# A change to a kernel

A Trainium2 kernel in Tile for eight cores. Each change is traced through the code before it is run; then its result is given, and at the end why.

## The inputs

From the reference program:

~~~python
kernel_name = 'mk_vit_tower_cls_d1_tok_img1024_r4_2f946e'
~~~

The reference program's inputs, by name, type and shape, before any split over the cores:

~~~text
x: bfloat16 [64, 3, 96, 96]
cls_tok: bfloat16 [1, 1, 256]
L0_tok_W: bfloat16 [768, 256]
L0_tok_b: bfloat16 [256]
L0_attn_norm1_w: bfloat16 [256]
L0_attn_norm1_b: bfloat16 [256]
L0_attn_wq: bfloat16 [256, 256]
L0_attn_bq: bfloat16 [256]
L0_attn_wk: bfloat16 [256, 256]
L0_attn_bk: bfloat16 [256]
L0_attn_wv: bfloat16 [256, 256]
L0_attn_bv: bfloat16 [256]
L0_attn_wg: bfloat16 [256, 256]
L0_attn_bg: bfloat16 [256]
L0_attn_wo: bfloat16 [256, 256]
L0_attn_bo: bfloat16 [256]
L0_attn_gn_w: bfloat16 [256]
L0_attn_gn_b: bfloat16 [256]
L0_attn_norm2_w: bfloat16 [256]
L0_attn_norm2_b: bfloat16 [256]
L0_attn_w_in: bfloat16 [256, 1364]
L0_attn_b_in: bfloat16 [1364]
L0_attn_w_out: bfloat16 [682, 256]
L0_attn_b_out: bfloat16 [256]
L0_ffn_gate_w: bfloat16 [64, 256]
L0_ffn_gate_bias: bfloat16 [64]
L0_ffn_eg_w: bfloat16 [64, 128, 256]
L0_ffn_eu_w: bfloat16 [64, 128, 256]
L0_ffn_ed_w: bfloat16 [64, 256, 128]
L0_ffn_sg_w: bfloat16 [256, 256]
L0_ffn_su_w: bfloat16 [256, 256]
L0_ffn_sd_w: bfloat16 [256, 256]
~~~

## The kernel

This version passes the check below.

~~~python
import numpy as np
from concourse import bass, mybir
BF, F16, F32 = mybir.dt.bfloat16, mybir.dt.float16, mybir.dt.float32
ACT = mybir.ActivationFunctionType
ALU = mybir.AluOpType
AX = mybir.AxisListType
EPS = 1e-5
TILES = [(0, 111), (111, 111), (222, 74)]
FCH = [(j * 128, min(128, 682 - j * 128)) for j in range(6)]
T = 296
def input_shard_spec():
    return {"x": (("core_a", "core_b", "hbm"), None, None, None)}
def _consts():
    import ml_dtypes
    ident = np.eye(128, dtype=np.float32)
    gamma = 1.0 - 2.0 ** (-5.0 - np.arange(16))
    tok = np.arange(111)
    img, pos = tok // 37, tok % 37
    diff = pos[None, :] - pos[:, None]
    ok = (img[None, :] == img[:, None]) & (diff >= 0)
    D = np.zeros((128, 4, 2, 2, 111), np.float32)
    for r in range(4):
        for ch in range(2):
            for par in range(2):
                h = ch * 8 + r * 2 + par
                D[:111, r, ch, par, :] = np.where(ok, 0.25 * gamma[h] ** np.maximum(diff, 0), 0.0)
    ind = np.zeros((2, 111), np.float32)
    ind[0, pos == 0] = 1.0
    ind[1, pos != 0] = 1.0
    par = np.zeros((128, 2), np.float32)
    p = np.arange(128)
    par[(p // 16) % 2 == 0, 0] = 1.0
    par[(p // 16) % 2 == 1, 1] = 1.0
    bf = ml_dtypes.bfloat16
    return dict(identb=ident.astype(bf), identh=ident.astype(np.float16), identf=ident,
                D=D.reshape(128, -1).astype(np.float16), ind=ind.astype(bf), par=par)
def kernel(tc, ins, outs):
    nc = tc.nc
    out = outs[0]
    C = {k: nc.inline_tensor(v, name="cst_" + k) for k, v in _consts().items()}
    w = {k.replace("L0_attn_", "").replace("L0_ffn_", "").replace("L0_", ""): v for k, v in ins.items()}
    from contextlib import ExitStack
    with ExitStack() as es:
        cp = es.enter_context(tc.tile_pool(name="const", bufs=1))
        sp = es.enter_context(tc.tile_pool(name="work", bufs=1))
        def load(eng, shape, src, name, dt=BF):
            t = cp.tile(shape, dt, name=name)
            eng.dma_start(out=t[:], in_=src)
            return t
        xs = cp.tile([96, 3, 8, 96], BF, name="xs")
        xv = w["x"].rearrange("b c (g py) w -> c b g (py w)", py=8)
        for c in range(3):
            nc.sync.dma_start(out=xs[:, c].rearrange("p py w -> p (py w)"), in_=xv[c])
        identb = load(nc.scalar, [128, 128], C["identb"][:, :], "identb")
        identh = load(nc.scalar, [128, 128], C["identh"][:, :], "identh", F16)
        identf = load(nc.scalar, [128, 128], C["identf"][:, :], "identf", F32)
        tokw = load(nc.scalar, [128, 6, 256], w["tok_W"].rearrange("(k p) e -> p k e", p=128), "tokw")
        ind = load(nc.scalar, [2, 111], C["ind"][:, :], "ind")
        par = load(nc.scalar, [128, 2], C["par"][:, :], "par", F32)
        clsb = cp.tile([2, 256], BF, name="clsb")
        nc.scalar.dma_start(out=clsb[0:1, :], in_=w["cls_tok"].rearrange("a b e -> (a b) e"))
        nc.scalar.dma_start(out=clsb[1:2, :], in_=w["tok_b"][None, :])
        vecs = cp.tile([32, 128], BF, name="vecs")
        nc.gpsimd.memset(vecs[:], 0.0)
        VI = {}
        row = 0
        for k in ["norm1_w", "norm1_b", "norm2_w", "norm2_b", "bq", "bk", "bg", "gn_w", "gn_b"]:
            nc.gpsimd.dma_start(out=vecs[row:row + 2, :], in_=w[k].rearrange("(a p) -> a p", p=128))
            VI[k] = row
            row += 2
        for k, off in (("bu", 0), ("bgg", 682)):
            nc.gpsimd.dma_start(out=vecs[row:row + 5, :], in_=w["b_in"][off:off + 640].rearrange("(a p) -> a p", p=128))
            nc.gpsimd.dma_start(out=vecs[row + 5:row + 6, 0:42], in_=w["b_in"][off + 640:off + 682][None, :])
            VI[k] = row
            row += 6
        rows = cp.tile([1, 3, 256], BF, name="rows")
        for i, k in enumerate(["bv", "bo", "b_out"]):
            nc.gpsimd.dma_start(out=rows[:, i, :], in_=w[k][None, :])
        W = {}
        for k in ["wq", "wk", "wv", "wg"]:
            W[k] = load(nc.sync, [128, 2, 256], w[k].rearrange("(k p) e -> p k e", p=128), k)
        Dm = load(nc.sync, [128, 4, 444], C["D"][:, :].rearrange("p (r f) -> p r f", r=4), "Dm", F16)
        W["wo"] = load(nc.sync, [128, 2, 256], w["wo"].rearrange("(k p) e -> p k e", p=128), "wo")
        w_in = load(nc.sync, [128, 2, 1364], w["w_in"].rearrange("(k p) e -> p k e", p=128), "w_in")
        w_out = cp.tile([128, 6, 256], BF, name="w_out")
        nc.sync.dma_start(out=w_out[:, 0:5, :], in_=w["w_out"][0:640, :].rearrange("(k p) e -> p k e", p=128))
        nc.sync.dma_start(out=w_out[0:42, 5, :], in_=w["w_out"][640:682, :])
        gw = load(nc.sync, [64, 256], w["gate_w"][:, :], "gw")
        gbias = cp.tile([128, 64], BF, name="gbias")
        nc.sync.dma_start(out=gbias[:], in_=w["gate_bias"][None, :].broadcast_to([128, 64]))
        gb32 = cp.tile([128, 64], F32, name="gb32")
        nc.gpsimd.tensor_scalar(gb32[:], gbias[:], 0.5, None, op0=ALU.add)
        epst = cp.tile([128, 2], F32, name="epst")
        nc.vector.memset(epst[:, 0:1], EPS)
        nc.vector.memset(epst[:, 1:2], EPS * EPS)
        onesr = cp.tile([1, 128], BF, name="onesr")
        nc.gpsimd.memset(onesr[:], 1.0)
        with tc.tile_pool(name="ps1", bufs=2, space=bass.MemoryType.PSUM) as ps, \
                tc.tile_pool(name="psa", bufs=1, space=bass.MemoryType.PSUM) as psa, \
                tc.tile_pool(name="wk", bufs=3) as wk:
            vps = ps.tile([128, 32], BF, tag="tr")
            nc.tensor.transpose(vps[:], vecs[:], identb[0:32, 0:32])
            vec = cp.tile([128, 32], F32, name="vec")
            nc.vector.tensor_copy(vec[:], vps[:])
            V = lambda k, j=0: vec[:, VI[k] + j:VI[k] + j + 1]
            gps = ps.tile([128, 2, 64], BF, tag="tr")
            for ch in range(2):
                nc.tensor.transpose(gps[:, ch, :], gw[:, ch * 128:(ch + 1) * 128], identb[0:64, 0:64])
            gT = cp.tile([128, 2, 64], BF, name="gT")
            nc.vector.tensor_copy(gT[:], gps[:])
            wvc = cp.tile([128, 2, 256], F16, name="wvc")
            mwv = cp.tile([128, 32], F32, name="mwv")
            nc.vector.tensor_reduce(mwv[:], W["wv"][:].rearrange("p k (h d) -> p (k h) d", d=16), AX.X, ALU.add)
            nc.vector.scalar_tensor_tensor(
                wvc[:].rearrange("p k (h d) -> p (k h) d", d=16), mwv[:].unsqueeze(2).broadcast_to([128, 32, 16]), -1.0 / 16,
                W["wv"][:].rearrange("p k (h d) -> p (k h) d", d=16), op0=ALU.mult, op1=ALU.add)
            bvc = cp.tile([1, 256], F16, name="bvc")
            mbv = cp.tile([1, 16], F32, name="mbv")
            bvv = rows[:, 0, :].rearrange("p (h d) -> p h d", d=16)
            nc.vector.tensor_reduce(mbv[:], bvv, AX.X, ALU.add)
            nc.vector.scalar_tensor_tensor(bvc[:].rearrange("p (h d) -> p h d", d=16), mbv[:].unsqueeze(2).broadcast_to([1, 16, 16]),
                                           -1.0 / 16, bvv, op0=ALU.mult, op1=ALU.add)
            pT = sp.tile([128, 6, 8, 37], BF, name="pT")
            nc.gpsimd.memset(pT[:, :, :, 0:1], 0.0)
            xr = sp.tile([96, 3, 6, 8, 16], BF, name="xr")
            for c in range(3):
                src = xs[:, c].rearrange("p py (gw px) -> p gw py px", px=16)
                (nc.vector.tensor_copy, nc.scalar.copy, nc.gpsimd.tensor_copy)[c](xr[:, c], src)
            for c in range(3):
                pp = ps.tile([128, 6, 96], BF, tag="tr")
                for g in range(6):
                    nc.tensor.transpose(pp[:, g, :], xr[:, c, g].rearrange("p py px -> p (py px)"), identb[0:96, 0:96])
                for half in range(2):
                    dst = pT[:, c * 2 + half, :, 1:37].rearrange("p b (gh gw) -> p gw b gh", gw=6)
                    src = pp[:].rearrange("p gw (b gh ph) -> p ph gw b gh", b=8, gh=6)[:, half]
                    (nc.vector.tensor_copy if half else nc.scalar.copy)(dst, src)
            def stats(src, n, tag):
                st = wk.tile([128, 6], F32, tag="st")
                mv = wk.tile([128, 2], F32, tag="mv" + tag)
                rs = wk.tile([128, 1], F32, tag="rs" + tag)
                nc.vector.bn_stats(st[:n], src)
                nc.vector.bn_aggr(mv[:n], st[:n])
                nc.scalar.activation(rs[:n], mv[:n, 1:2], ACT.Sqrt, bias=epst[:n, 0:1])
                nc.vector.reciprocal(rs[:n], rs[:n])
                return mv, rs
            hs, x0, xnT = [], [], sp.tile([128, 2, T], F16, name="xnT")
            def transpose_affine(z, n, t0, dst, kw, kb):
                tp = ps.tile([128, 2, 112], F16, tag="tr")
                for ch in range(2):
                    nc.tensor.transpose(tp[:, ch, :n], z[:n, ch * 128:(ch + 1) * 128], identh[0:n, 0:n])
                if kw is None:
                    nc.vector.tensor_copy(dst[:, :, t0:t0 + n], tp[:, :, :n])
                    return
                nc.scalar.activation(dst[:, 0, t0:t0 + n], tp[:, 0, :n], ACT.Identity, bias=V(kb, 0), scale=V(kw, 0))
                nc.vector.tensor_scalar(dst[:, 1, t0:t0 + n], tp[:, 1, :n], V(kw, 1), V(kb, 1), op0=ALU.mult, op1=ALU.add)
            for i, (t0, n) in enumerate(TILES):
                hp = ps.tile([128, 256], F32, tag="mm")
                pv = pT[:].rearrange("p k b t -> p k (b t)")
                nc.tensor.matmul(hp[:n], ind[:, :n], clsb[:], start=True, stop=False)
                for kc in range(6):
                    nc.tensor.matmul(hp[:n], pv[:, kc, t0:t0 + n], tokw[:, kc, :], start=False, stop=kc == 5)
                mv, rs = stats(hp[:n], n, "a")
                h = sp.tile([128, 256], F32, name=f"h{i}")
                nc.scalar.copy(h[:n], hp[:n])
                xx = sp.tile([128, 256], F32, name=f"x0{i}")
                nc.vector.tensor_scalar(xx[:n], hp[:n], mv[:n, 0:1], rs[:n], op0=ALU.subtract, op1=ALU.mult)
                v2 = wk.tile([128, 1], F32, tag="v2")
                nc.scalar.activation(v2[:n], mv[:n, 1:2], ACT.Sqrt, bias=epst[:n, 1:2], scale=1.0 + EPS)
                nc.vector.reciprocal(v2[:n], v2[:n])
                z = wk.tile([128, 256], F16, tag="z")
                nc.vector.tensor_scalar(z[:n], hp[:n], mv[:n, 0:1], v2[:n], op0=ALU.subtract, op1=ALU.mult)
                hs.append(h)
                x0.append(xx)
                transpose_affine(z, n, t0, xnT, "norm1_w", "norm1_b")
            qT = sp.tile([128, 2, T], F16, name="qT")
            kT = [sp.tile([128, 2, T], F16, name=f"kT{j}") for j in range(2)]
            gate = sp.tile([128, 2, T], F16, name="gate")
            gateb = sp.tile([128, 2, T], F16, name="gateb")
            for ch in range(2):
                m = slice(ch * 128, ch * 128 + 128)
                q = ps.tile([128, T], F32, tag="mm")
                for k in range(2):
                    nc.tensor.matmul(q[:], W["wq"][:, k, m], xnT[:, k, :], start=k == 0, stop=k == 1)
                nc.scalar.activation(qT[:, ch, :], q[:], ACT.Identity, bias=V("bq", ch))
                kk = ps.tile([128, T], F32, tag="mm")
                for k in range(2):
                    nc.tensor.matmul(kk[:], W["wk"][:, k, m], xnT[:, k, :], start=k == 0, stop=k == 1)
                for j in range(2):
                    nc.vector.tensor_scalar(kT[j][:, ch, :], kk[:], V("bk", ch), par[:, j:j + 1], op0=ALU.add, op1=ALU.mult)
            vs = []
            for i, (t0, n) in enumerate(TILES):
                vp = ps.tile([128, 256], F32, tag="mm")
                nc.tensor.matmul(vp[:n], onesr[:, :n], bvc[:], start=True, stop=False)
                for k in range(2):
                    nc.tensor.matmul(vp[:n], xnT[:, k, t0:t0 + n], wvc[:, k, :], start=False, stop=k == 1)
                v = sp.tile([128, 256], F16, name=f"v{i}")
                nc.scalar.copy(v[:n], vp[:n])
                vs.append(v)
            for ch in range(2):
                m = slice(ch * 128, ch * 128 + 128)
                gp = ps.tile([128, T], F32, tag="mm")
                for k in range(2):
                    nc.tensor.matmul(gp[:], W["wg"][:, k, m], xnT[:, k, :], start=k == 0, stop=k == 1)
                nc.scalar.activation(gate[:, ch, :], gp[:], ACT.Silu, bias=V("bg", ch))
                nc.gpsimd.tensor_scalar(gateb[:, ch, :], gate[:, ch, :], V("gn_b", ch), None, op0=ALU.mult)
            x2T = sp.tile([128, 2, T], F16, name="x2T")
            r1 = []
            for i, (t0, n) in enumerate(TILES):
                sT = wk.tile([128, 4, 4, 111], F16, tag="sT")
                for r in range(4):
                    sps = psa.tile([128, 4, 111], F32, tag=f"s{r}")
                    for ch in range(2):
                        for j in range(2):
                            nc.tensor.matmul(sps[:n, ch * 2 + j, :n], kT[j][r * 32:r * 32 + 32, ch, t0:t0 + n],
                                             qT[r * 32:r * 32 + 32, ch, t0:t0 + n], start=True, stop=True)
                    nc.vector.tensor_tensor(sT[:n, r, :, :n], sps[:n, :, :n],
                                            Dm[:n, r, :].rearrange("p (a q) -> p a q", a=4)[:, :, :n], op=ALU.mult)
                rp = ps.tile([128, 256], F32, tag="mm")
                for hd in range(16):
                    ch, r, j = hd // 8, (hd % 8) // 2, hd % 2
                    nc.tensor.matmul(rp[:n, hd * 16:hd * 16 + 16], sT[:n, r, ch * 2 + j, :n], vs[i][:n, hd * 16:hd * 16 + 16],
                                     start=True, stop=True)
                sq = wk.tile([128, 256], F32, tag="sq")
                nc.scalar.activation(sq[:n], rp[:n], ACT.Square, scale=0.25)
                var = wk.tile([128, 16], F32, tag="var")
                nc.vector.tensor_reduce(var[:n], sq[:n].rearrange("p (h d) -> p h d", d=16), AX.X, ALU.add)
                nc.scalar.activation(var[:n], var[:n], ACT.Sqrt, bias=epst[:n, 0:1])
                nc.vector.reciprocal(var[:n], var[:n])
                gn = wk.tile([128, 256], F16, tag="z")
                nc.vector.tensor_tensor(gn[:n].rearrange("p (h d) -> p h d", d=16), rp[:n].rearrange("p (h d) -> p h d", d=16),
                                        var[:n].unsqueeze(2).broadcast_to([n, 16, 16]), op=ALU.mult)
                tp = ps.tile([128, 2, 112], F16, tag="tr")
                mT = wk.tile([128, 2, 111], F16, tag="mT")
                for ch in range(2):
                    nc.tensor.transpose(tp[:, ch, :n], gn[:n, ch * 128:(ch + 1) * 128], identh[0:n, 0:n])
                    nc.vector.scalar_tensor_tensor(mT[:, ch, :n], tp[:, ch, :n], V("gn_w", ch), gate[:, ch, t0:t0 + n],
                                                   op0=ALU.mult, op1=ALU.mult)
                ap_ = ps.tile([128, 256], F32, tag="mm")
                nc.tensor.matmul(ap_[:n], onesr[:, :n], rows[:, 1, :], start=True, stop=False)
                for ch in range(2):
                    nc.tensor.matmul(ap_[:n], gateb[:, ch, t0:t0 + n], W["wo"][:, ch, :], start=False, stop=False)
                for ch in range(2):
                    nc.tensor.matmul(ap_[:n], mT[:, ch, :n], W["wo"][:, ch, :], start=False, stop=ch == 1)
                x1 = wk.tile([128, 256], F32, tag="x1")
                nc.vector.tensor_tensor(x1[:n], ap_[:n], x0[i][:n], op=ALU.add)
                rr = sp.tile([128, 256], F32, name=f"r1{i}")
                nc.gpsimd.tensor_tensor(rr[:n], x1[:n], hs[i][:n], op=ALU.add)
                r1.append(rr)
                mv, rs = stats(x1[:n], n, "b")
                z = wk.tile([128, 256], F16, tag="z")
                nc.vector.tensor_scalar(z[:n], x1[:n], mv[:n, 0:1], rs[:n], op0=ALU.subtract, op1=ALU.mult)
                transpose_affine(z, n, t0, x2T, "norm2_w", "norm2_b")
        h2 = [sp.tile([128, 256], F32, name=f"h2{i}") for i in range(3)]
        xT = sp.tile([128, 2, T], F16, name="xT")
        combT = sp.tile([64, T], F16, name="combT")
        with tc.tile_pool(name="psf", bufs=2, space=bass.MemoryType.PSUM) as pf, \
                tc.tile_pool(name="pso", bufs=1, space=bass.MemoryType.PSUM) as po, \
                tc.tile_pool(name="wf", bufs=3) as wf:
            ops = [po.tile([128, 256], F32, name=f"o{i}") for i in range(3)]
            for i, (t0, n) in enumerate(TILES):
                nc.tensor.matmul(ops[i][:n], onesr[:, :n], rows[:, 2, :], start=True, stop=False)
            for j, (f0, fn) in enumerate(FCH):
                up = pf.tile([128, T], F32, tag="u")
                gp = pf.tile([128, T], F32, tag="g")
                for k in range(2):
                    nc.tensor.matmul(up[:fn], w_in[:, k, f0:f0 + fn], x2T[:, k, :], start=k == 0, stop=k == 1)
                for k in range(2):
                    nc.tensor.matmul(gp[:fn], w_in[:, k, 682 + f0:682 + f0 + fn], x2T[:, k, :], start=k == 0, stop=k == 1)
                s = wf.tile([128, T], F16, tag="s")
                nc.scalar.activation(s[:fn], up[:fn], ACT.Silu, bias=V("bu", j)[:fn])
                f = wf.tile([128, T], F16, tag="f")
                nc.vector.scalar_tensor_tensor(f[:fn], gp[:fn], V("bgg", j)[:fn], s[:fn], op0=ALU.add, op1=ALU.mult)
                for i, (t0, n) in enumerate(TILES):
                    nc.tensor.matmul(ops[i][:n], f[:fn, t0:t0 + n], w_out[:fn, j, :], start=False, stop=j == 5)
            for i, (t0, n) in enumerate(TILES):
                nc.vector.tensor_tensor(h2[i][:n], ops[i][:n], r1[i][:n], op=ALU.add)
                st = wf.tile([128, 6], F32, tag="st")
                mv = wf.tile([128, 2], F32, tag="mv")
                rs = wf.tile([128, 1], F32, tag="rs")
                nc.vector.bn_stats(st[:n], h2[i][:n])
                nc.vector.bn_aggr(mv[:n], st[:n])
                nc.scalar.activation(rs[:n], mv[:n, 1:2], ACT.Sqrt, bias=epst[:n, 0:1])
                nc.vector.reciprocal(rs[:n], rs[:n])
                z = wf.tile([128, 256], F16, tag="z")
                nc.vector.tensor_scalar(z[:n], h2[i][:n], mv[:n, 0:1], rs[:n], op0=ALU.subtract, op1=ALU.mult)
                tp = pf.tile([128, 2, 112], F16, tag="u")
                for ch in range(2):
                    nc.tensor.transpose(tp[:, ch, :n], z[:n, ch * 128:(ch + 1) * 128], identh[0:n, 0:n])
                nc.scalar.copy(xT[:, :, t0:t0 + n], tp[:, :, :n])
                lp = pf.tile([128, 64], F32, tag="g")
                for ch in range(2):
                    nc.tensor.matmul(lp[:n], xT[:, ch, t0:t0 + n], gT[:, ch, :], start=ch == 0, stop=ch == 1)
                sc = wf.tile([128, 64], F32, tag="sc")
                nc.scalar.activation(sc[:n], lp[:n], ACT.Tanh, scale=0.5)
                nc.vector.scalar_tensor_tensor(sc[:n], sc[:n], 0.5, gb32[:n], op0=ALU.mult, op1=ALU.add)
                gs = wf.tile([128, 8], F32, tag="gs")
                nc.vector.tensor_reduce(gs[:n], sc[:n].rearrange("p (g e) -> p g e", e=8), AX.X, ALU.max)
                m8 = wf.tile([128, 8], F32, tag="m8")
                nc.vector.max(m8[:n], gs[:n])
                nc.vector.tensor_scalar(gs[:n], gs[:n], m8[:n, 3:4], None, op0=ALU.is_ge)
                nc.vector.tensor_tensor(sc[:n].rearrange("p (g e) -> p g e", e=8), sc[:n].rearrange("p (g e) -> p g e", e=8),
                                        gs[:n].unsqueeze(2).broadcast_to([n, 8, 8]), op=ALU.mult)
                t8 = wf.tile([128, 8], F32, tag="t8")
                nc.vector.max(t8[:n], sc[:n])
                sm = wf.tile([128, 1], F32, tag="sm")
                nc.vector.tensor_reduce(sm[:n], t8[:n, 0:6], AX.X, ALU.add)
                nc.vector.tensor_scalar(sm[:n], sm[:n], 1e-8, None, op0=ALU.add)
                nc.vector.reciprocal(sm[:n], sm[:n])
                cw = wf.tile([128, 64], F32, tag="cw")
                nc.vector.tensor_scalar(cw[:n], sc[:n], sm[:n], None, op0=ALU.mult)
                comb = wf.tile([128, 64], F16, tag="comb")
                nc.vector.scalar_tensor_tensor(comb[:n], sc[:n], t8[:n, 5:6], cw[:n], op0=ALU.is_ge, op1=ALU.mult)
                ctp = pf.tile([64, 112], F16, tag="g")
                nc.tensor.transpose(ctp[:, :n], comb[:n, :], identh[0:n, 0:n])
                nc.scalar.copy(combT[:, t0:t0 + n], ctp[:, :n])
        fin = sp.tile([128, 3, 256], BF, name="fin")
        nc.gpsimd.memset(fin[:], 0.0)
        combB = sp.tile([128, 64, T], F16, name="combB")
        with tc.tile_pool(name="pb", bufs=4, space=bass.MemoryType.PSUM) as pb:
            for e in range(64):
                cb = pb.tile([128, T], F32, tag="cb")
                nc.tensor.matmul(cb[:], identh[0:64, e:e + 1].broadcast_to([64, 128]), combT[:], start=True, stop=True)
                if e % 2:
                    nc.vector.tensor_copy(combB[:, e, :], cb[:])
                else:
                    nc.scalar.copy(combB[:, e, :], cb[:])
        with tc.tile_pool(name="pm", bufs=2, space=bass.MemoryType.PSUM) as pm, \
                tc.tile_pool(name="py", bufs=1, space=bass.MemoryType.PSUM) as py, \
                tc.tile_pool(name="wm", bufs=3) as wm:
            yp = [py.tile([128, 256], F32, name=f"y{i}") for i in range(3)]
            for e in range(66):
                wn = wm.tile([128, 3, 256], BF, tag="wn")
                if e < 64:
                    nc.sync.dma_start(out=wn[:, 0, :], in_=w["eg_w"][e])
                    nc.sync.dma_start(out=wn[:, 1, :], in_=w["eu_w"][e])
                    nc.sync.dma_start(out=wn[:, 2, :].rearrange("p (k i) -> p k i", k=2), in_=w["ed_w"][e].rearrange("(k p) i -> p k i", p=128))
                else:
                    c = e - 64
                    nc.sync.dma_start(out=wn[:, 0, :], in_=w["sg_w"][c * 128:c * 128 + 128, :])
                    nc.sync.dma_start(out=wn[:, 1, :], in_=w["su_w"][c * 128:c * 128 + 128, :])
                    nc.sync.dma_start(out=wn[:, 2, :].rearrange("p (k i) -> p k i", k=2),
                                      in_=w["sd_w"][:, c * 128:c * 128 + 128].rearrange("(k p) i -> p k i", p=128))
                wp = py.tile([128, 6, 128], BF, tag="wp")
                for b in range(6):
                    nc.tensor.transpose(wp[:, b, :], wn[:].rearrange("p a f -> p (a f)")[:, b * 128:b * 128 + 128], identb[:])
                wt = wm.tile([128, 6, 128], BF, tag="wt")
                nc.vector.tensor_copy(wt[:, 0:3], wp[:, 0:3])
                nc.scalar.copy(wt[:, 3:6], wp[:, 3:6])
                gp = pm.tile([128, T], F32, tag="g")
                up = pm.tile([128, T], F32, tag="u")
                for k in range(2):
                    nc.tensor.matmul(gp[:], wt[:, k, :], xT[:, k, :], start=k == 0, stop=k == 1)
                for k in range(2):
                    nc.tensor.matmul(up[:], wt[:, 2 + k, :], xT[:, k, :], start=k == 0, stop=k == 1)
                s = wm.tile([128, T], F16, tag="s")
                nc.scalar.activation(s[:], gp[:], ACT.Silu)
                mm = wm.tile([128, T], F16, tag="mm")
                if e < 64:
                    uc = wm.tile([128, T], F16, tag="uc")
                    nc.vector.tensor_tensor(uc[:], up[:], combB[:, e, :], op=ALU.mult)
                    nc.vector.tensor_tensor(mm[:], uc[:], s[:], op=ALU.mult)
                else:
                    nc.vector.tensor_tensor(mm[:], up[:], s[:], op=ALU.mult)
                wd = wt[:, 4:6, :].rearrange("p k h -> p (k h)")
                for i, (t0, n) in enumerate(TILES):
                    nc.tensor.matmul(yp[i][:n], mm[:, t0:t0 + n], wd, start=e == 0, stop=e == 65)
            for i, (t0, n) in enumerate(TILES):
                nc.vector.tensor_tensor(fin[:n, i, :], yp[i][:n], h2[i][:n], op=ALU.add)
        every = sp.tile([128, 8, 768], BF, name="every")
        with tc.collective(replica_groups=[list(range(8))], shared_outs=[every[:]], sems=1) as cc:
            (recv,) = cc.sems
            cc.remote_dma_broadcast_einops(every[:], fin[:].rearrange("p t d -> p (t d)"), remote_sem=recv, repeat="R p f -> S p R f")
            cc.wait_inc(recv, 16, acquire=[every[:]])
        ov = out.rearrange("(r i) n d -> (i n) r d", r=8)
        for i, (t0, n) in enumerate(TILES):
            (nc.sync, nc.scalar, nc.gpsimd)[i].dma_start(out=ov[t0:t0 + n], in_=every[:n, :, i * 256:(i + 1) * 256])
~~~

## The check

Each version is built for the chip and then run in the instruction-level simulator with its race detector on. The run must end, and the outputs must be finite and agree with the reference within bounds. A version can fail by a data race, a semaphore race, a deadlock, NaN or inf, wrong values, a read of memory that it has not written, or a refusal by the build. The simulator fills memory that was never written with NaN and refuses most reads of bytes that still belong to an earlier tile. Tile gives a tile its slot at its first write; tiles of one tag take their slots in the order in which the code first writes them, while other ready work may be reordered; a deadlock over slots is found when the kernel is built.

## Change 1, to the kernel above

~~~diff
--- before.py
+++ after.py
@@ -5,11 +5,13 @@
 ALU = mybir.AluOpType
 AX = mybir.AxisListType
 EPS = 1e-5
-TILES = [(0, 111), (111, 111), (222, 74)]
+TILES = [(0, 111), (112, 111), (224, 74)]
 FCH = [(j * 128, min(128, 682 - j * 128)) for j in range(6)]
-T = 296
+T = 298
 def input_shard_spec():
-    return {"x": (("core_a", "core_b", "hbm"), None, None, None)}
+    ax = ("core_a", "core_b", "hbm")
+    return {"x": (ax, None, None, None), "L0_ffn_eg_w": (ax, None, None), "L0_ffn_eu_w": (ax, None, None),
+            "L0_ffn_ed_w": (ax, None, None)}
 def _consts():
     import ml_dtypes
     ident = np.eye(128, dtype=np.float32)
@@ -32,8 +34,11 @@
     par[(p // 16) % 2 == 0, 0] = 1.0
     par[(p // 16) % 2 == 1, 1] = 1.0
     bf = ml_dtypes.bfloat16
-    return dict(identb=ident.astype(bf), identh=ident.astype(np.float16), identf=ident,
-                D=D.reshape(128, -1).astype(np.float16), ind=ind.astype(bf), par=par)
+    e64 = np.arange(64, dtype=np.float32)
+    lists = np.concatenate([(e64[:, None] < e64[None, :]).astype(np.float32), np.ones((64, 64), np.float32), e64[:, None]], 1)
+    iot = np.concatenate([np.tile(e64[None, :], (64, 1)), e64[:, None]], 1)
+    return dict(identb=ident.astype(bf), identh=ident.astype(np.float16),
+                D=D.reshape(128, -1).astype(np.float16), ind=ind.astype(bf), par=par, lists=lists.astype(bf), iot=iot)
 def kernel(tc, ins, outs):
     nc = tc.nc
     out = outs[0]
@@ -53,7 +58,6 @@
             nc.sync.dma_start(out=xs[:, c].rearrange("p py w -> p (py w)"), in_=xv[c])
         identb = load(nc.scalar, [128, 128], C["identb"][:, :], "identb")
         identh = load(nc.scalar, [128, 128], C["identh"][:, :], "identh", F16)
-        identf = load(nc.scalar, [128, 128], C["identf"][:, :], "identf", F32)
         tokw = load(nc.scalar, [128, 6, 256], w["tok_W"].rearrange("(k p) e -> p k e", p=128), "tokw")
         ind = load(nc.scalar, [2, 111], C["ind"][:, :], "ind")
         par = load(nc.scalar, [128, 2], C["par"][:, :], "par", F32)
@@ -88,6 +92,18 @@
         gw = load(nc.sync, [64, 256], w["gate_w"][:, :], "gw")
         gbias = cp.tile([128, 64], BF, name="gbias")
         nc.sync.dma_start(out=gbias[:], in_=w["gate_bias"][None, :].broadcast_to([128, 64]))
+        lists = load(nc.sync, [64, 129], C["lists"][:, :], "lists")
+        iot = load(nc.sync, [64, 65], C["iot"][:, :], "iot", F32)
+        wsn = cp.tile([128, 2, 3, 256], BF, name="wsn")
+        nc.sync.dma_start(out=wsn[:, :, 0, :], in_=w["sg_w"].rearrange("(c p) h -> p c h", p=128))
+        nc.sync.dma_start(out=wsn[:, :, 1, :], in_=w["su_w"].rearrange("(c p) h -> p c h", p=128))
+        for c in range(2):
+            nc.sync.dma_start(out=wsn[:, c, 2, :].rearrange("p (k i) -> p k i", k=2),
+                              in_=w["sd_w"][:, c * 128:c * 128 + 128].rearrange("(p k) i -> p k i", k=2))
+        wen = cp.tile([128, 8, 3, 256], BF, name="wen", tag="big")
+        nc.sync.dma_start(out=wen[:, :, 0, :], in_=w["eg_w"].rearrange("l i h -> i l h"))
+        nc.sync.dma_start(out=wen[:, :, 1, :], in_=w["eu_w"].rearrange("l i h -> i l h"))
+        nc.sync.dma_start(out=wen[:, :, 2, :], in_=w["ed_w"].rearrange("l (p k) i -> p l (k i)", k=2))
         gb32 = cp.tile([128, 64], F32, name="gb32")
         nc.gpsimd.tensor_scalar(gb32[:], gbias[:], 0.5, None, op0=ALU.add)
         epst = cp.tile([128, 2], F32, name="epst")
@@ -95,15 +111,16 @@
         nc.vector.memset(epst[:, 1:2], EPS * EPS)
         onesr = cp.tile([1, 128], BF, name="onesr")
         nc.gpsimd.memset(onesr[:], 1.0)
-        with tc.tile_pool(name="ps1", bufs=2, space=bass.MemoryType.PSUM) as ps, \
-                tc.tile_pool(name="psa", bufs=1, space=bass.MemoryType.PSUM) as psa, \
-                tc.tile_pool(name="wk", bufs=3) as wk:
-            vps = ps.tile([128, 32], BF, tag="tr")
+        with tc.tile_pool(name="psA", bufs=2, space=bass.MemoryType.PSUM) as pab, \
+                tc.tile_pool(name="psS", bufs=1, space=bass.MemoryType.PSUM) as psS, \
+                tc.tile_pool(name="wk", bufs=2) as wk:
+            ps = psa = pf = po = pab
+            vps = ps.tile([128, 32], BF, tag="A", name="pA")
             nc.tensor.transpose(vps[:], vecs[:], identb[0:32, 0:32])
             vec = cp.tile([128, 32], F32, name="vec")
             nc.vector.tensor_copy(vec[:], vps[:])
             V = lambda k, j=0: vec[:, VI[k] + j:VI[k] + j + 1]
-            gps = ps.tile([128, 2, 64], BF, tag="tr")
+            gps = ps.tile([128, 2, 64], BF, tag="A", name="pA")
             for ch in range(2):
                 nc.tensor.transpose(gps[:, ch, :], gw[:, ch * 128:(ch + 1) * 128], identb[0:64, 0:64])
             gT = cp.tile([128, 2, 64], BF, name="gT")
@@ -127,7 +144,7 @@
                 src = xs[:, c].rearrange("p py (gw px) -> p gw py px", px=16)
                 (nc.vector.tensor_copy, nc.scalar.copy, nc.gpsimd.tensor_copy)[c](xr[:, c], src)
             for c in range(3):
-                pp = ps.tile([128, 6, 96], BF, tag="tr")
+                pp = ps.tile([128, 6, 96], BF, tag="A", name="pA")
                 for g in range(6):
                     nc.tensor.transpose(pp[:, g, :], xr[:, c, g].rearrange("p py px -> p (py px)"), identb[0:96, 0:96])
                 for half in range(2):
@@ -143,9 +160,14 @@
                 nc.scalar.activation(rs[:n], mv[:n, 1:2], ACT.Sqrt, bias=epst[:n, 0:1])
                 nc.vector.reciprocal(rs[:n], rs[:n])
                 return mv, rs
+            def padded(name):
+                t = sp.tile([128, 2, T], F16, name=name)
+                nc.gpsimd.memset(t[:, :, 111:112], 0.0)
+                nc.gpsimd.memset(t[:, :, 223:224], 0.0)
+                return t
             hs, x0, xnT = [], [], sp.tile([128, 2, T], F16, name="xnT")
             def transpose_affine(z, n, t0, dst, kw, kb):
-                tp = ps.tile([128, 2, 112], F16, tag="tr")
+                tp = ps.tile([128, 2, 112], F16, tag="A", name="pA")
                 for ch in range(2):
                     nc.tensor.transpose(tp[:, ch, :n], z[:n, ch * 128:(ch + 1) * 128], identh[0:n, 0:n])
                 if kw is None:
@@ -154,15 +176,15 @@
                 nc.scalar.activation(dst[:, 0, t0:t0 + n], tp[:, 0, :n], ACT.Identity, bias=V(kb, 0), scale=V(kw, 0))
                 nc.vector.tensor_scalar(dst[:, 1, t0:t0 + n], tp[:, 1, :n], V(kw, 1), V(kb, 1), op0=ALU.mult, op1=ALU.add)
             for i, (t0, n) in enumerate(TILES):
-                hp = ps.tile([128, 256], F32, tag="mm")
+                hp = ps.tile([128, 256], F32, tag="B", name="pB")
                 pv = pT[:].rearrange("p k b t -> p k (b t)")
                 nc.tensor.matmul(hp[:n], ind[:, :n], clsb[:], start=True, stop=False)
                 for kc in range(6):
-                    nc.tensor.matmul(hp[:n], pv[:, kc, t0:t0 + n], tokw[:, kc, :], start=False, stop=kc == 5)
+                    nc.tensor.matmul(hp[:n], pv[:, kc, i * 111:i * 111 + n], tokw[:, kc, :], start=False, stop=kc == 5)
                 mv, rs = stats(hp[:n], n, "a")
                 h = sp.tile([128, 256], F32, name=f"h{i}")
                 nc.scalar.copy(h[:n], hp[:n])
-                xx = sp.tile([128, 256], F32, name=f"x0{i}")
+                xx = sp.tile([128, 256], F32, name=f"x0{i}", tag=f"x0{i}")
                 nc.vector.tensor_scalar(xx[:n], hp[:n], mv[:n, 0:1], rs[:n], op0=ALU.subtract, op1=ALU.mult)
                 v2 = wk.tile([128, 1], F32, tag="v2")
                 nc.scalar.activation(v2[:n], mv[:n, 1:2], ACT.Sqrt, bias=epst[:n, 1:2], scale=1.0 + EPS)
@@ -172,24 +194,48 @@
                 hs.append(h)
                 x0.append(xx)
                 transpose_affine(z, n, t0, xnT, "norm1_w", "norm1_b")
+            wsT = sp.tile([128, 2, 6, 128], BF, name="wsT")
+            weT = sp.tile([128, 8, 6, 128], BF, name="weT")
+            wall = sp.tile([128, 8, 8, 768], BF, name="wall")
+            def prep(src, dst, q):
+                wp = psS.tile([128, 6, 128], BF, tag=f"S{q % 4}", name="wp")
+                sv = src.rearrange("p a f -> p (a f)")
+                for b in range(6):
+                    nc.tensor.transpose(wp[:, b, :], sv[:, b * 128:b * 128 + 128], identb[:])
+                e1, e2 = (nc.vector.tensor_copy, nc.scalar.copy) if q % 2 else (nc.scalar.copy, nc.vector.tensor_copy)
+                e1(dst[:, 0:4], wp[:, 0:4])
+                e2(dst[:, 4:6].rearrange("p a f -> p (a f)").rearrange("p (h k) -> p k h", k=2), wp[:, 4:6])
+            def weights_prep():
+                for pc in range(4):
+                    for l in (2 * pc, 2 * pc + 1):
+                        prep(wen[:, l], weT[:, l], l)
+                    dst = wall[:, :, 2 * pc:2 * pc + 2, :].rearrange("p r l f -> p r (l f)")
+                    with tc.collective(replica_groups=[list(range(8))], shared_outs=[dst], sems=1) as cc:
+                        (recv,) = cc.sems
+                        cc.remote_dma_broadcast_einops(dst, weT[:, 2 * pc:2 * pc + 2].rearrange("p l a f -> p (l a f)"),
+                                                       remote_sem=recv, repeat="R p f -> S p R f")
+                        cc.wait_inc(recv, 16, acquire=[dst])
+                for c in range(2):
+                    prep(wsn[:, c], wsT[:, c], c)
+            weights_prep()
             qT = sp.tile([128, 2, T], F16, name="qT")
             kT = [sp.tile([128, 2, T], F16, name=f"kT{j}") for j in range(2)]
             gate = sp.tile([128, 2, T], F16, name="gate")
             gateb = sp.tile([128, 2, T], F16, name="gateb")
             for ch in range(2):
                 m = slice(ch * 128, ch * 128 + 128)
-                q = ps.tile([128, T], F32, tag="mm")
+                q = ps.tile([128, T], F32, tag="B", name="pB")
                 for k in range(2):
                     nc.tensor.matmul(q[:], W["wq"][:, k, m], xnT[:, k, :], start=k == 0, stop=k == 1)
                 nc.scalar.activation(qT[:, ch, :], q[:], ACT.Identity, bias=V("bq", ch))
-                kk = ps.tile([128, T], F32, tag="mm")
+                kk = ps.tile([128, T], F32, tag="B", name="pB")
                 for k in range(2):
                     nc.tensor.matmul(kk[:], W["wk"][:, k, m], xnT[:, k, :], start=k == 0, stop=k == 1)
                 for j in range(2):
                     nc.vector.tensor_scalar(kT[j][:, ch, :], kk[:], V("bk", ch), par[:, j:j + 1], op0=ALU.add, op1=ALU.mult)
             vs = []
             for i, (t0, n) in enumerate(TILES):
-                vp = ps.tile([128, 256], F32, tag="mm")
+                vp = ps.tile([128, 256], F32, tag="B", name="pB")
                 nc.tensor.matmul(vp[:n], onesr[:, :n], bvc[:], start=True, stop=False)
                 for k in range(2):
                     nc.tensor.matmul(vp[:n], xnT[:, k, t0:t0 + n], wvc[:, k, :], start=False, stop=k == 1)
@@ -198,24 +244,24 @@
                 vs.append(v)
             for ch in range(2):
                 m = slice(ch * 128, ch * 128 + 128)
-                gp = ps.tile([128, T], F32, tag="mm")
+                gp = ps.tile([128, T], F32, tag="B", name="pB")
                 for k in range(2):
                     nc.tensor.matmul(gp[:], W["wg"][:, k, m], xnT[:, k, :], start=k == 0, stop=k == 1)
                 nc.scalar.activation(gate[:, ch, :], gp[:], ACT.Silu, bias=V("bg", ch))
                 nc.gpsimd.tensor_scalar(gateb[:, ch, :], gate[:, ch, :], V("gn_b", ch), None, op0=ALU.mult)
-            x2T = sp.tile([128, 2, T], F16, name="x2T")
+            x2T = padded("x2T")
             r1 = []
             for i, (t0, n) in enumerate(TILES):
-                sT = wk.tile([128, 4, 4, 111], F16, tag="sT")
+                sT = wk.tile([128, 4, 4, 111], F16, tag="sT", bufs=2)
                 for r in range(4):
-                    sps = psa.tile([128, 4, 111], F32, tag=f"s{r}")
+                    sps = psS.tile([128, 4, 111], F32, tag=f"S{r}", name="sps")
                     for ch in range(2):
                         for j in range(2):
                             nc.tensor.matmul(sps[:n, ch * 2 + j, :n], kT[j][r * 32:r * 32 + 32, ch, t0:t0 + n],
                                              qT[r * 32:r * 32 + 32, ch, t0:t0 + n], start=True, stop=True)
                     nc.vector.tensor_tensor(sT[:n, r, :, :n], sps[:n, :, :n],
                                             Dm[:n, r, :].rearrange("p (a q) -> p a q", a=4)[:, :, :n], op=ALU.mult)
-                rp = ps.tile([128, 256], F32, tag="mm")
+                rp = ps.tile([128, 256], F32, tag="B", name="pB")
                 for hd in range(16):
                     ch, r, j = hd // 8, (hd % 8) // 2, hd % 2
                     nc.tensor.matmul(rp[:n, hd * 16:hd * 16 + 16], sT[:n, r, ch * 2 + j, :n], vs[i][:n, hd * 16:hd * 16 + 16],
@@ -229,19 +275,19 @@
                 gn = wk.tile([128, 256], F16, tag="z")
                 nc.vector.tensor_tensor(gn[:n].rearrange("p (h d) -> p h d", d=16), rp[:n].rearrange("p (h d) -> p h d", d=16),
                                         var[:n].unsqueeze(2).broadcast_to([n, 16, 16]), op=ALU.mult)
-                tp = ps.tile([128, 2, 112], F16, tag="tr")
+                tp = ps.tile([128, 2, 112], F16, tag="A", name="pA")
                 mT = wk.tile([128, 2, 111], F16, tag="mT")
                 for ch in range(2):
                     nc.tensor.transpose(tp[:, ch, :n], gn[:n, ch * 128:(ch + 1) * 128], identh[0:n, 0:n])
                     nc.vector.scalar_tensor_tensor(mT[:, ch, :n], tp[:, ch, :n], V("gn_w", ch), gate[:, ch, t0:t0 + n],
                                                    op0=ALU.mult, op1=ALU.mult)
-                ap_ = ps.tile([128, 256], F32, tag="mm")
+                ap_ = ps.tile([128, 256], F32, tag="B", name="pB")
                 nc.tensor.matmul(ap_[:n], onesr[:, :n], rows[:, 1, :], start=True, stop=False)
                 for ch in range(2):
                     nc.tensor.matmul(ap_[:n], gateb[:, ch, t0:t0 + n], W["wo"][:, ch, :], start=False, stop=False)
                 for ch in range(2):
                     nc.tensor.matmul(ap_[:n], mT[:, ch, :n], W["wo"][:, ch, :], start=False, stop=ch == 1)
-                x1 = wk.tile([128, 256], F32, tag="x1")
+                x1 = wk.tile([128, 256], F32, tag="sq", name="x1")
                 nc.vector.tensor_tensor(x1[:n], ap_[:n], x0[i][:n], op=ALU.add)
                 rr = sp.tile([128, 256], F32, name=f"r1{i}")
                 nc.gpsimd.tensor_tensor(rr[:n], x1[:n], hs[i][:n], op=ALU.add)
@@ -250,18 +296,19 @@
                 z = wk.tile([128, 256], F16, tag="z")
                 nc.vector.tensor_scalar(z[:n], x1[:n], mv[:n, 0:1], rs[:n], op0=ALU.subtract, op1=ALU.mult)
                 transpose_affine(z, n, t0, x2T, "norm2_w", "norm2_b")
-        h2 = [sp.tile([128, 256], F32, name=f"h2{i}") for i in range(3)]
-        xT = sp.tile([128, 2, T], F16, name="xT")
-        combT = sp.tile([64, T], F16, name="combT")
-        with tc.tile_pool(name="psf", bufs=2, space=bass.MemoryType.PSUM) as pf, \
-                tc.tile_pool(name="pso", bufs=1, space=bass.MemoryType.PSUM) as po, \
-                tc.tile_pool(name="wf", bufs=3) as wf:
-            ops = [po.tile([128, 256], F32, name=f"o{i}") for i in range(3)]
+            h2 = [sp.tile([128, 256], F32, name=f"h2{i}", tag=f"x0{i}") for i in range(3)]
+            xT = padded("xT")
+            comb = sp.tile([128, 3, 64], F16, name="comb")
+            nc.gpsimd.memset(comb[:], 0.0)
+            onec = cp.tile([128, 1], F16, name="onec")
+            nc.gpsimd.memset(onec[:], 1.0)
+            wf = wk
+            ops = [psS.tile([128, 256], F32, tag=f"S{i}", name=f"o{i}") for i in range(3)]
             for i, (t0, n) in enumerate(TILES):
                 nc.tensor.matmul(ops[i][:n], onesr[:, :n], rows[:, 2, :], start=True, stop=False)
             for j, (f0, fn) in enumerate(FCH):
-                up = pf.tile([128, T], F32, tag="u")
-                gp = pf.tile([128, T], F32, tag="g")
+                up = pf.tile([128, T], F32, tag="A", name="pA")
+                gp = pf.tile([128, T], F32, tag="B", name="pB")
                 for k in range(2):
                     nc.tensor.matmul(up[:fn], w_in[:, k, f0:f0 + fn], x2T[:, k, :], start=k == 0, stop=k == 1)
                 for k in range(2):
@@ -283,11 +330,11 @@
                 nc.vector.reciprocal(rs[:n], rs[:n])
                 z = wf.tile([128, 256], F16, tag="z")
                 nc.vector.tensor_scalar(z[:n], h2[i][:n], mv[:n, 0:1], rs[:n], op0=ALU.subtract, op1=ALU.mult)
-                tp = pf.tile([128, 2, 112], F16, tag="u")
+                tp = pf.tile([128, 2, 112], F16, tag="A", name="pA")
                 for ch in range(2):
                     nc.tensor.transpose(tp[:, ch, :n], z[:n, ch * 128:(ch + 1) * 128], identh[0:n, 0:n])
                 nc.scalar.copy(xT[:, :, t0:t0 + n], tp[:, :, :n])
-                lp = pf.tile([128, 64], F32, tag="g")
+                lp = pf.tile([128, 64], F32, tag="B", name="pB")
                 for ch in range(2):
                     nc.tensor.matmul(lp[:n], xT[:, ch, t0:t0 + n], gT[:, ch, :], start=ch == 0, stop=ch == 1)
                 sc = wf.tile([128, 64], F32, tag="sc")
@@ -308,69 +355,84 @@
                 nc.vector.reciprocal(sm[:n], sm[:n])
                 cw = wf.tile([128, 64], F32, tag="cw")
                 nc.vector.tensor_scalar(cw[:n], sc[:n], sm[:n], None, op0=ALU.mult)
-                comb = wf.tile([128, 64], F16, tag="comb")
-                nc.vector.scalar_tensor_tensor(comb[:n], sc[:n], t8[:n, 5:6], cw[:n], op0=ALU.is_ge, op1=ALU.mult)
-                ctp = pf.tile([64, 112], F16, tag="g")
-                nc.tensor.transpose(ctp[:, :n], comb[:n, :], identh[0:n, 0:n])
-                nc.scalar.copy(combT[:, t0:t0 + n], ctp[:, :n])
-        fin = sp.tile([128, 3, 256], BF, name="fin")
-        nc.gpsimd.memset(fin[:], 0.0)
-        combB = sp.tile([128, 64, T], F16, name="combB")
-        with tc.tile_pool(name="pb", bufs=4, space=bass.MemoryType.PSUM) as pb:
-            for e in range(64):
-                cb = pb.tile([128, T], F32, tag="cb")
-                nc.tensor.matmul(cb[:], identh[0:64, e:e + 1].broadcast_to([64, 128]), combT[:], start=True, stop=True)
-                if e % 2:
-                    nc.vector.tensor_copy(combB[:, e, :], cb[:])
-                else:
-                    nc.scalar.copy(combB[:, e, :], cb[:])
-        with tc.tile_pool(name="pm", bufs=2, space=bass.MemoryType.PSUM) as pm, \
-                tc.tile_pool(name="py", bufs=1, space=bass.MemoryType.PSUM) as py, \
-                tc.tile_pool(name="wm", bufs=3) as wm:
-            yp = [py.tile([128, 256], F32, name=f"y{i}") for i in range(3)]
-            for e in range(66):
-                wn = wm.tile([128, 3, 256], BF, tag="wn")
-                if e < 64:
-                    nc.sync.dma_start(out=wn[:, 0, :], in_=w["eg_w"][e])
-                    nc.sync.dma_start(out=wn[:, 1, :], in_=w["eu_w"][e])
-                    nc.sync.dma_start(out=wn[:, 2, :].rearrange("p (k i) -> p k i", k=2), in_=w["ed_w"][e].rearrange("(k p) i -> p k i", p=128))
-                else:
-                    c = e - 64
-                    nc.sync.dma_start(out=wn[:, 0, :], in_=w["sg_w"][c * 128:c * 128 + 128, :])
-                    nc.sync.dma_start(out=wn[:, 1, :], in_=w["su_w"][c * 128:c * 128 + 128, :])
-                    nc.sync.dma_start(out=wn[:, 2, :].rearrange("p (k i) -> p k i", k=2),
-                                      in_=w["sd_w"][:, c * 128:c * 128 + 128].rearrange("(k p) i -> p k i", p=128))
-                wp = py.tile([128, 6, 128], BF, tag="wp")
-                for b in range(6):
-                    nc.tensor.transpose(wp[:, b, :], wn[:].rearrange("p a f -> p (a f)")[:, b * 128:b * 128 + 128], identb[:])
-                wt = wm.tile([128, 6, 128], BF, tag="wt")
-                nc.vector.tensor_copy(wt[:, 0:3], wp[:, 0:3])
-                nc.scalar.copy(wt[:, 3:6], wp[:, 3:6])
-                gp = pm.tile([128, T], F32, tag="g")
-                up = pm.tile([128, T], F32, tag="u")
-                for k in range(2):
-                    nc.tensor.matmul(gp[:], wt[:, k, :], xT[:, k, :], start=k == 0, stop=k == 1)
-                for k in range(2):
-                    nc.tensor.matmul(up[:], wt[:, 2 + k, :], xT[:, k, :], start=k == 0, stop=k == 1)
-                s = wm.tile([128, T], F16, tag="s")
+                nc.vector.scalar_tensor_tensor(comb[:n, i, :], sc[:n], t8[:n, 5:6], cw[:n], op0=ALU.is_ge, op1=ALU.mult)
+            yp = [psS.tile([128, 256], F32, tag=f"S{i}", name=f"y{i}") for i in range(3)]
+            def gu(wg):
+                gp = pab.tile([128, T], F32, tag="A", name="pA")
+                up = pab.tile([128, T], F32, tag="B", name="pB")
+                for k in range(2):
+                    nc.tensor.matmul(gp[:], wg(k), xT[:, k, :], start=k == 0, stop=k == 1)
+                for k in range(2):
+                    nc.tensor.matmul(up[:], wg(2 + k), xT[:, k, :], start=k == 0, stop=k == 1)
+                s = wk.tile([128, T], F16, tag="s", name="s")
                 nc.scalar.activation(s[:], gp[:], ACT.Silu)
-                mm = wm.tile([128, T], F16, tag="mm")
-                if e < 64:
-                    uc = wm.tile([128, T], F16, tag="uc")
-                    nc.vector.tensor_tensor(uc[:], up[:], combB[:, e, :], op=ALU.mult)
-                    nc.vector.tensor_tensor(mm[:], uc[:], s[:], op=ALU.mult)
-                else:
-                    nc.vector.tensor_tensor(mm[:], up[:], s[:], op=ALU.mult)
-                wd = wt[:, 4:6, :].rearrange("p k h -> p (k h)")
+                return s, up
+            def down(m, wd, first=False, last=False):
                 for i, (t0, n) in enumerate(TILES):
-                    nc.tensor.matmul(yp[i][:n], mm[:, t0:t0 + n], wd, start=e == 0, stop=e == 65)
+                    nc.tensor.matmul(yp[i][:n], m[:, t0:t0 + n], wd, start=first, stop=last, skip_group_check=True)
+            cp_ = psS.tile([64, 4], F32, tag="S3", name="cnt")
+            for i, (t0, n) in enumerate(TILES):
+                nc.tensor.matmul(cp_[:, 0:1], comb[:n, i, :], onec[:n], start=i == 0, stop=i == 2)
+            used = sp.tile([64, 1], BF, name="used")
+            usedf = sp.tile([64, 1], F32, name="usedf")
+            nc.vector.tensor_scalar(used[:], cp_[:, 0:1], 0.0, None, op0=ALU.is_gt)
+            nc.vector.tensor_scalar(usedf[:], cp_[:, 0:1], 0.0, None, op0=ALU.is_gt)
+            cq = psS.tile([64, 4], F32, tag="S3", name="cq")
+            nc.tensor.matmul(cq[:, 0:1], lists[:, 0:64], used[:], start=True, stop=True)
+            nc.tensor.matmul(cq[:, 1:2], lists[:, 64:128], used[:], start=True, stop=True)
+            t4 = sp.tile([64, 4], F32, name="t4")
+            nc.vector.tensor_scalar(t4[:, 0:1], cq[:, 0:1], iot[:, 64:65], None, op0=ALU.subtract)
+            nc.vector.tensor_tensor(t4[:, 1:2], cq[:, 1:2], t4[:, 0:1], op=ALU.subtract)
+            nc.vector.tensor_tensor(t4[:, 2:3], cq[:, 0:1], t4[:, 1:2], op=ALU.subtract)
+            nc.vector.scalar_tensor_tensor(t4[:, 3:4], t4[:, 2:3], usedf[:], t4[:, 1:2], op0=ALU.mult, op1=ALU.add)
+            oneh = sp.tile([64, 64], BF, name="oneh")
+            nc.vector.tensor_scalar(oneh[:], iot[:, 0:64], t4[:, 3:4], None, op0=ALU.is_equal)
+            lp_ = psS.tile([1, 64], F32, tag="S3", name="lp_")
+            nc.tensor.matmul(lp_[:], lists[:, 128:129], oneh[:], start=True, stop=True)
+            lst = sp.tile([1, 72], mybir.dt.int32, name="lst")
+            nc.gpsimd.memset(lst[:], 0)
+            nc.vector.tensor_copy(lst[:, 4:68], lp_[:])
+            nc.vector.tensor_scalar(lst[:, 0:1], cq[0:1, 1:2], 0.5, 0.25, op0=ALU.mult, op1=ALU.add)
+            for c in range(2):
+                s, up = gu(lambda b: wsT[:, c, b, :])
+                m = wk.tile([128, T], F16, tag="ms", name="ms")
+                nc.vector.tensor_tensor(m[:], up[:], s[:], op=ALU.mult)
+                down(m, wsT[:, c, 4:6, :].rearrange("p a f -> p (a f)"), first=c == 0)
+            mm = [sp.tile([128, T], F16, name=f"mm{j}") for j in range(2)]
+            for j in range(2):
+                nc.gpsimd.memset(mm[j][:], 0.0)
+            wflat = wall[:].rearrange("p r l f -> p (r l f)")
+            npair = nc.values_load(lst[0:1, 0:1], min_val=0, max_val=32)
+            WB = lambda e, b, nb=1: wflat[:, bass.ds(e * 768 + b * 128, nb * 128)]
+            PE = [mybir.EngineType.PE]
+            with tc.For_i(0, npair, 1, iteration_sync="reg_based") as it:
+                _, ee = nc.values_load_multi_w_load_instructions(lst[0:1, bass.ds(it * 2 + 2, 4)], engines=PE, min_val=0, max_val=63)
+                cb = psS.tile([128, 2, T], F16, tag="S3", name="cb")
+                su = []
+                for j in range(2):
+                    su.append(gu(lambda b: WB(ee[2 + j], b)))
+                    for i, (t0, n) in enumerate(TILES):
+                        n = min(112, T - t0)
+                        nc.tensor.transpose(cb[:, j, t0:t0 + n], comb[:n, i, bass.ds(ee[2 + j], 1)].broadcast_to([n, 128]), identh[0:n, 0:n])
+                for j in range(2):
+                    down(mm[j], WB(ee[j], 4, 2))
+                for j in range(2):
+                    s, up = su[j]
+                    uc = wk.tile([128, T], F16, tag="uc", name="uc")
+                    nc.vector.tensor_tensor(uc[:], s[:], cb[:, j, :], op=ALU.mult)
+                    nc.vector.tensor_tensor(mm[j][:], up[:], uc[:], op=ALU.mult)
+            _, ee = nc.values_load_multi_w_load_instructions(lst[0:1, bass.ds(npair * 2 + 2, 2)], engines=PE, min_val=0, max_val=63)
+            for j in range(2):
+                down(mm[j], WB(ee[j], 4, 2), last=j == 1)
+            fin = sp.tile([128, 3, 256], BF, name="fin")
+            nc.gpsimd.memset(fin[:], 0.0)
             for i, (t0, n) in enumerate(TILES):
                 nc.vector.tensor_tensor(fin[:n, i, :], yp[i][:n], h2[i][:n], op=ALU.add)
-        every = sp.tile([128, 8, 768], BF, name="every")
+        every = cp.tile([128, 8, 768], BF, name="every", tag="big")
         with tc.collective(replica_groups=[list(range(8))], shared_outs=[every[:]], sems=1) as cc:
             (recv,) = cc.sems
             cc.remote_dma_broadcast_einops(every[:], fin[:].rearrange("p t d -> p (t d)"), remote_sem=recv, repeat="R p f -> S p R f")
             cc.wait_inc(recv, 16, acquire=[every[:]])
         ov = out.rearrange("(r i) n d -> (i n) r d", r=8)
         for i, (t0, n) in enumerate(TILES):
-            (nc.sync, nc.scalar, nc.gpsimd)[i].dma_start(out=ov[t0:t0 + n], in_=every[:n, :, i * 256:(i + 1) * 256])
+            (nc.sync, nc.scalar, nc.gpsimd)[i].dma_start(out=ov[i * 111:i * 111 + n], in_=every[:n, :, i * 256:(i + 1) * 256])
~~~

### Trace

1. The hunks in order.
 - `TILES` becomes (0,111), (112,111), (224,74) and `T` becomes 298. The expert weights become sharded inputs.
 - `identf` goes; `lists`, `iot`, `wsn`, `wen` (tag "big") arrive.
 - PSUM becomes `psA` (tags A, B, bufs 2) and `psS` (S0 to S3, bufs 1). `wk` drops to 2 buffers.
 - `padded` is defined; the patch matmul indexes `i * 111`. `x0{i}` gains a tag that `h2` reuses.
 - `wsT`, `weT`, `wall`, `prep` and four broadcasts are new.
 - `x2T` and `xT` come from `padded`; `x1` shares tag "sq"; `comb` becomes one [128,3,64] tile.
 - The 66-trip loop becomes counting, a list, two shared passes, and a `For_i` over pairs with delayed down matmuls.
 - `every` moves to tag "big"; output rows use `i * 111`.

2. PSUM space. A and B with 2 buffers take 4 banks; S0 to S3 take 4. The total is 8 of 8. The widest tiles are `sps` 4*111*4 = 1776 bytes, `wp` 1536 bytes, `cb` 2*298*2 = 1192 bytes and [128,298] fp32 at 1192 bytes. Each fits a 2048-byte bank.

3. SBUF space, in bytes per partition, with each tile rounded to 32.
 - const: `xs` 4608, identities 512, `tokw` 3072, `ind`/`par`/`clsb`/`vecs` 1024, `rows` 1536, four projections 4096, `Dm` 3552, `wo` 1024, `w_in` 5472, `w_out` 3072, `gw`/`gbias` 640, `lists`/`iot` 576, `wsn` 3072, "big" 12288, small vectors and `wvc`, `gT`, `bvc`, `onec` 2688. Sum 47232.
 - work: `pT` 3552, `xr` 4608, `h` 3072, `x0`/`h2` 3072, `xnT` 1216, `wsT` 3072, `weT` 12288, `wall` 98304, q/k/gate tiles 6080, `v` 1536, `x2T` 1216, `r1` 3072, `xT` 1216, `comb` 384, list tiles 512, `mm` 1216, `fin` 1536. Sum 145952.
 - wk: 8928 for one set, twice 17856.
 The total is 211040. The Trainium skill's SBUF page gives about 208 KiB = 212992 usable. It fits with about 1,800 bytes left.

4. Weight layout. `wen[:, l, 0:2]` has rows i and 256 columns h, so blocks 0 to 3 transpose to [h, i] for gate and up. `ed_w` is read as `"l (p k) i -> p l (k i)"`, so block 4+k holds rows h = 2p+k. After the transpose, `"p (h k) -> p k h"` writes column 2p+k, which restores h order. For `wall`, `e * 768` with [r, l, f] flattened gives e = 8r + l, the shard order. No mismatch appears.

5. Slots of S tags. `prep` uses S0..S3 twice, then S0, S1 for the shared weights; each is freed by its two copies. `sps`, `ops`, `yp` follow in code order. S3 passes through `cnt`, `cq`, `lp_`, then `cb`. Is any needed while its successor is demanded? `cq` is last read by `lst[:, 0:1]`, written after `lp_` is allocated and its matmul traced. `lp_` needs `oneh`, which needs `t4`; the release of `cq` waits for `lst[:, 0:1]`, which needs only `cq` and the `lst` memset. But that write follows `nc.vector.tensor_copy(lst[:, 4:68], lp_[:])` in program order, on one engine.

6. That step is pursued: `lp_` cannot be written until `cq` is released, and `cq`'s last read stands behind a copy that reads `lp_`. The two writes hit disjoint columns of `lst` (4:68 and 0:1), so no data edge ties the second to the first. The stated rule allows other ready work to be reordered; the read of `cq` is ready and can be taken before the copy. It is not a cycle in dependences, and closes on that freedom.

7. The list. `cq[:,0]` counts used experts below e; `t4[:,1]` is the total plus unused below e; `t4[:,3]` selects one of them. Positions are a permutation of 0..63. With count 5, `lst[0]` converts 2.75 and needs 3, so rounding to nearest is required; with count 4 it converts 2.25 to 2. The Trainium skill does not state the integer conversion's rounding. An odd pair's second member is unused and its `comb` column is zero.

8. The pair loop. At it = 0 `ee` is lst[2:6]: entries 2, 3 are 0 from the memset and `mm` is zero, so the first down adds zero. At it = 1 the down uses lst[4:6], the previous pair. At it = 31 the slice is 64:68. The tail reads lst[66:68] for npair = 32, inside 72. The tile lives in two slots each of A, B and "s" across both j, which matches bufs 2.

9. `cb` transposes: for i = 0, 1 n becomes 112, and i = 2 gives 74. Row 111 of `comb` is zero by memset. Starts 0, 112, 224 and counts 112, 112, 74 are even, so the Trainium skill's PSUM page warning on 2-byte transposes written by pairs is met. `uc` and `mm[j]` each have one PSUM input. Columns 111 and 223 of `cb` are written.

10. `yp` accumulation starts at c == 0 in three separate banks, and no other start lands there until `last`. Nothing clears the bits between.

11. `every` on tag "big" follows `wen`, whose readers are the local `prep` transposes; the collective names `every` in `shared_outs`. The first write waits for the slot. No new fault shows in the printed lines.

12. The gap columns. T = 298 leaves columns 111 and 223 outside all tiles: tile 0 writes 0..110, tile 1 writes 112..222, tile 2 writes 224..297. Who writes them? For `x2T` and `xT` the answer is `nc.gpsimd.memset(t[:, :, 111:112], 0.0)` and the one for 223. For `xnT` the line stays `sp.tile([128, 2, T], F16, name="xnT")`, with no `padded`. Its only writes are in `transpose_affine`, at `dst[:, 0, t0:t0 + n]` and `dst[:, 1, t0:t0 + n]` with n = 111, 111, 74.

13. Who reads those columns? `nc.tensor.matmul(q[:], W["wq"][:, k, m], xnT[:, k, :], ...)` streams all 298 columns, at ch 0, k 0 already; the `wk` and `wg` matmuls do too. The tile has its own name in a bufs=1 pool, so no earlier tile left finite bytes there. The bytes are unwritten on every schedule and hold the fill NaN.

14. Where does it spread? q[:, 111] and q[:, 223] become NaN, then `qT`, `kT`, `gate` and `gateb` in those columns. Later reads use t0:t0+n, so outputs would not carry it. The read itself remains, and the values on the way are not finite.

15. Ranking. The certain fault is the `xnT` read, on every schedule and early in the run, before the new expert loop. The rounding of `lst[0]` is only an unstated point. The forecast is a failure by a read of never-written memory, first at the `wq` matmul over `xnT`; its form could also be reported as NaN on the way.

Verdict before the run: it reads memory that it has not written, or goes out of bounds (chance of passing: 6 in 100).

### Result

The version read memory that it had not written, or went out of bounds.

~~~text
concourse.bass_interp.WorkerFailure: Worker process crashed during simulation: 1 (exit code 1), 2 (exit code 1), 3 (exit code 1), 4 (exit code 1), 5 (exit code 1), 6 (exit code 1), 7 (exit code 1), 8 (exit code 1)
Worker 1 raised RuntimeError: Attempt to read data for sbuf tensor xnT_236 (id: 40) accessed memory that's partially uninitialized
(The other workers' errors are in this exception's `raised`, and on stderr.)
~~~

## Trying a fix

Steps 12 and 13 found it. `xnT_236` in the message is the `xnT` tile, and its "partially uninitialized" bytes are columns 111 and 223. Worker 1's message names no reading instruction. The repair gives `xnT` the zeroing that `x2T` and `xT` already get from `padded`.

~~~diff
--- before.py
+++ after.py
@@ -166,5 +166,5 @@
                 nc.gpsimd.memset(t[:, :, 223:224], 0.0)
                 return t
-            hs, x0, xnT = [], [], sp.tile([128, 2, T], F16, name="xnT")
+            hs, x0, xnT = [], [], padded("xnT")
             def transpose_affine(z, n, t0, dst, kw, kb):
                 tp = ps.tile([128, 2, 112], F16, tag="A", name="pA")
~~~

With columns 111 and 223 zeroed, all 298 columns of `xnT` are written before the three projections stream them, and `qT`, `kT` and `gate` stay finite. The tile keeps its shape, so space is unchanged. The other gap columns, in `x2T`, `xT` and `cb`, are already covered. What remains is code that the first fault hid: the broadcasts, the rounding of `lst[:, 0:1]` and the pair loop. Passing is likelier than not. Chance of passing: 77 in 100.

The patched version passed the check.

The run confirms that the memsets which `padded` issues close the refused read, and that the broadcasts and the pair loop pass in the simulator; the patched version was not run on a chip. The call `weights_prep()`, which issues the four weight broadcasts, stands in the code before the `wq` matmul, so the first run does not show that the fault hid them. The patch cures the fault: every column of `xnT` now has a writer. It gives up nothing of the change, and the code shows no other gap to mend. The rounding is tested only if a core's count of used experts is odd.

## Why change 1 failed

The rule is the simulator's, from the message: a read like this matmul's, whose bytes were partly never written, is refused, whether or not they reach an output. Before the change, `TILES = [(0, 111), (111, 111), (222, 74)]` with `T = 296` left no column between tiles, so the writes at `t0:t0 + n` filled all of `xnT`.

On a chip the gap columns would hold leftover bytes. A matmul output column depends on its own moving column, and later reads of `qT`, `kT`, `gate` and `gateb` take only `t0:t0 + n`, apart from the multiply that makes `gateb` from `gate` column by column, so by the code they reach no output: only the checker objects (not run on a chip).

The trace in hindsight. The forecast was right. Steps 12 and 13 decided it. Step 2 holds; its sums recount: 1776, 1536, 1192, 8 banks. The NaN that step 14 follows into `qT`, `kT`, `gate` and `gateb` was never reached, since the read was refused first. Step 6 rested on the scheduler being free to take the `cq` read before the copy from `lp_`, and step 7 left the integer rounding open. The patched version keeps both lines and passes, which bears out step 6's finding of no deadlock. The rounding matters only for an odd count of used experts, and that count is not printed, so step 7's point stays open. Step 3's total recounts to 211040, and the build accepted the space.

To carry over. When a change inserts gap columns between tiles, list every tensor of the new width that is still read whole, and find for each one the write that fills the gaps.
